# A change to a kernel

A Trainium2 kernel in raw Bass. Each change is traced through the code before it is run; then its result is given, and at the end why.

## The inputs

From the reference program:

~~~python
kernel_name = 'mk_decoder_preln_d2_seqx_r4_845cf4'
~~~

The reference program's inputs, by name, type and shape:

~~~text
x: float32 [8, 112, 512]
ctx_512: float32 [8, 375, 128]
L0_attn_Wq: float32 [512, 2048]
L0_attn_bq: float32 [2048]
L0_attn_Wk: float32 [512, 512]
L0_attn_bk: float32 [512]
L0_attn_Wv: float32 [512, 512]
L0_attn_bv: float32 [512]
L0_attn_Wo: float32 [2048, 512]
L0_attn_bo: float32 [512]
L0_attn_sinks: float32 [32]
L0_xattn_Wq: float32 [2048, 512]
L0_xattn_w_kc_q: float32 [16, 128, 384]
L0_xattn_w_kc_kv: float32 [16, 128, 128]
L0_xattn_W_qr: float32 [16, 384, 64]
L0_xattn_W_kr: float32 [16, 128, 64]
L0_xattn_Wo: float32 [512, 2048]
L0_ffn_w_fc: float32 [2048, 512]
L0_ffn_w_proj: float32 [512, 2048]
L1_attn_Wq: float32 [2048, 512]
L1_attn_Wk: float32 [512, 512]
L1_attn_Wv: float32 [512, 512]
L1_attn_Wo: float32 [512, 2048]
L1_xattn_Wq: float32 [512, 512]
L1_xattn_Wkv_expand: float32 [1024, 128]
L1_xattn_Wout: float32 [512, 512]
L1_ffn_Wg: float32 [2, 512, 8]
L1_ffn_bg: float32 [2, 8]
L1_ffn_Wup: float32 [6, 512, 256]
L1_ffn_bup: float32 [6, 256]
L1_ffn_Wsw: float32 [6, 256, 256]
L1_ffn_bsw: float32 [6, 256]
L1_ffn_Wdn: float32 [6, 256, 512]
L1_ffn_bdn: float32 [6, 512]
L1_ffn_Wsu: float32 [512, 512]
L1_ffn_bsu: float32 [512]
L1_ffn_Wsa: float32 [256, 256]
L1_ffn_bsa: float32 [256]
L1_ffn_Wsd: float32 [512, 512]
L1_ffn_bsd: float32 [512]
~~~

## The kernel

This version passes the check below. Parts that the changes do not touch are left out, as marked.

~~~python
from contextlib import ExitStack
from itertools import islice
import numpy as np
import concourse.bass as bass
from concourse import mybir
F = mybir.dt.float32
R = mybir.dt.float32r
A = mybir.AluOpType
ACT = mybir.ActivationFunctionType
AX = mybir.AxisListType
NB, S, D, L = 8, 112, 512, 375
LP = 384
T = NB * S
P, NT = 128, NB * S // 128
HT = 4 * S
# ... lines 16 to 54 left out
def build(nc, g):
# ... lines 56 to 63 left out
    with ExitStack() as ctx:
# ... lines 65 to 83 left out
        XT = at("XT", [128, 2, 4, T], R, rXT)
        QO = at("QO", [128, 17, 8, S], F, rQO)
# ... lines 86 to 101 left out
        mv = misc("mv", [P, 2, 2])
        rs = misc("rs", [P, 2, 8])
# ... lines 104 to 109 left out
        eps = misc("eps", [128, 4])
# ... lines 111 to 195 left out
        def done(sem, *point, by=1):
            count[sem] = count.get(sem, 0) + by
            assert live[0] or (sem, point) not in value, (sem, point)
            value[sem, point] = count[sem]
            return handle(sem), by
        def landed(sem, *point):
            return done(sem, *point, by=16)
        def upon(sem, *point):
            return handle(sem), value[sem, point] if live[0] else 1
# ... lines 205 to 242 left out
        def round_w(e, k):
# ... lines 244 to 248 left out
            e.activation(slot(k)[:, 0, 0:n], stg[k % NSTG][:, 0:n], ACT.Copy).then_inc(*done("act_w", k))
        def rest_w(e, k):
            n = width(k)
            e.wait_ge(*upon("act_w", k))
            e.tensor_tensor(slot(k)[:, 1, 0:n], stg[k % NSTG][:, 0:n], slot(k)[:, 0, 0:n].bitcast(F),
                            A.subtract).then_inc(*done(*low_part(k)))
# ... lines 255 to 257 left out
        def ln_front(e, tag, t, dst, held=None, mv=mv, rs=rs):
# ... lines 259 to 261 left out
            e.bn_aggr(mv[:, k, :], st6[:, k, 0:1, :].rearrange("p a c -> p (a c)")).then_inc(*done("dve_ln", tag, t, "mv"))
            e.wait_ge(*upon("act_ln", tag, t, "root"))
            e.reciprocal(rs[:, k, 2:3], rs[:, k, 1:2]).then_inc(*done("dve_ln", tag, t, "rstd"))
            if held:
                e.wait_ge(*upon(*held))
            e.wait_ge(*upon("dve_ln", tag, t, "rstd"))
            e.tensor_scalar(dst, x[:, t, :], mv[:, k, 0:1], rs[:, k, 2:3], A.subtract, A.mult).then_inc(*done("dve_ln", tag, t, "xn"))
        def ln_root(e, tag, t):
            e.wait_ge(*upon("dve_ln", tag, t, "mv"))
            e.activation(rs[:, t % 2, 1:2], mv[:, t % 2, 1:2], ACT.Sqrt, bias=eps[:, 0:1], scale=1.0).then_inc(*done("act_ln", tag, t, "root"))
# ... lines 272 to 274 left out
        def ln_hi(e, tag, t, bank):
            e.wait_ge(*upon("pe_ln", tag, t))
            e.activation(XTt(0, t), k4(bank), ACT.Copy).then_inc(*done("act_ln", tag, t, "hi"))
        def ln_lo(e, tag, t, bank):
            e.wait_ge(*upon("act_ln", tag, t, "hi"))
            e.tensor_tensor(XTt(1, t), k4(bank), XTt(0, t).bitcast(F), A.subtract).then_inc(*done("dve_ln", tag, t, "lo"))
# ... lines 281 to 343 left out
        def act_proj0(e):
            e.wait_ge(*upon("dve_p0", "eps", 2))
# ... lines 346 to 368 left out
        def rope0(e, u):
            kind, i, half = units0[u]
# ... lines 371 to 383 left out
        def dve_proj0(e):
            for i, v in enumerate((1e-5, 1e-6, 1e-11)):
                e.memset(eps[:, i:i + 1], v).then_inc(*done("dve_p0", "eps", i))
            e.memset(xn[1][:, 0:128], 0.0).then_inc(*done("dve_p0", "blank"))
            def stats(t):
# ... lines 389 to 392 left out
                e.bn_aggr(mv[:, k, :], st6[:, k, 0:1, :].rearrange("p a c -> p (a c)")).then_inc(*done("dve_ln", "x", t, "mv"))
            def norm(t):
                k = t % 2
                e.wait_ge(*upon("act_ln", "x", t, "root"))
                e.reciprocal(rs[:, k, 2:3], rs[:, k, 1:2]).then_inc(*done("dve_ln", "x", t, "rstd"))
# ... lines 398 to 400 left out
                e.scalar_tensor_tensor(out=xn[k][:, :], in0=x[:, t, :], scalar=mv[:, k, 0:1], in1=rs[:, k, 2:3].to_broadcast([P, D]),
                                       op0=A.subtract, op1=A.mult).then_inc(*done("dve_ln", "x", t, "xn"))
# ... lines 403 to 440 left out
            e.tensor_tensor(skl[:, :], M("sinks", S), skh[:, :].bitcast(F), A.subtract).then_inc(*done("dve_p0", "sinks"))
# ... lines 442 to 445 left out
        def pool_proj0(e):
            def sums(u):
                kind, i, half = units0[u]
                u0, u1, u2, u3 = [rt[u % 2][:, j, :].rearrange("p (b s) -> p b s", b=4) for j in range(4)]
                if kind == "q0":
                    outs = [q_at(half, i // 4, 2 * (i % 4) + ab) for ab in range(2)]
                else:
                    outs = [Kt[:, 2 * i + ab, half * HT:(half + 1) * HT].rearrange("p (b s) -> p b s", b=4) for ab in range(2)]
                e.wait_ge(*upon("dve_p0", u, "b"))
                e.tensor_tensor(outs[0], u0, u1, A.subtract)
# ... lines 456 to 474 left out
        U0, W0, U1 = 32, 16, 16
# ... lines 476 to 487 left out
        def pe_att0(e):
            def scores(w):
# ... lines 490 to 498 left out
                for h in range(4):
                    for ab in range(2):
                        for i in range(4):
                            p = slice(32 * i, 32 * i + 32)
                            last = e.matmul(bank0(i)[:, h, 0:S], QO[p, 1 + w, 2 * h + ab, :],
# ... lines 504 to 518 left out
            def values(u):
# ... lines 520 to 522 left out
                for i in range(2):
                    last = e.matmul(PS[64 * i:64 * i + 64, 6 + u % 2, 0:HT], V[:, b, (kvh + i) * 64:(kvh + i) * 64 + 64],
# ... lines 525 to 548 left out
        def fill_kz(e, stage, b, src, kz):
            for i in range(4):
                p = slice(32 * i, 32 * i + 32)
                last = e.activation(kz[p, :, i, :], src[p, :, b * S:(b + 1) * S], ACT.Copy)
            last.then_inc(*done(stage, "kz", b))
        def act_att0(e):
            def turned(u):
# ... lines 556 to 558 left out
                e.activation(PT[u % 2][:, :, :].rearrange("p (i j) s -> p i j s", i=2), pairv(4),
                             ACT.Copy).then_inc(*done("act_a0", "pt", u))
            def power(u):
# ... lines 562 to 565 left out
                e.activation(Sk[k][:, :, :].rearrange("p (i j) s -> p i j s", i=2), unit0(u), ACT.Exp,
                             scale=0.125).then_inc(*done("act_a0", "exp", u))
            def out(u):
                e.wait_ge(*upon("pe_a0", "pv", u))
                g = 4 * (u % 2)
                e.activation(QO[:, u // 2, g:g + 4, :], psv(6 + u % 2), ACT.Copy).then_inc(*done("act_a0", "o", u))
            e.wait_ge(*upon("pe_ln", "x", NT - 1))
            e.activation(one[:, :], C("ident"), ACT.Copy)
            e.activation(maskR[:, :], C("mask0", S), ACT.Copy).then_inc(*done("act_a0", "mask"))
            for w in range(W0 + 2):
# ... lines 576 to 582 left out
                if w == W0:
                    o_hi(e, "o0", 0)
# ... lines 585 to 588 left out
                if w >= W0:
                    o_hi(e, "o0", 2 * (w - W0) + 1)
                if w > 1:
                    out(2 * w - 3)
                if w > W0:
                    o_hi(e, "o0", 2)
        def dve_att0(e):
# ... lines 596 to 601 left out
            def sums(u):
# ... lines 603 to 606 left out
                e.reciprocal(rc[:, k, :], sm[:, k, :]).then_inc(*done("dve_a0", "rc", u))
# ... lines 608 to 629 left out
                    share(2 * w)
                if w in (2, 3):
                    rest_w(e, piece["o0", w - 1][0])
        def o_src(c, n):
            return QO[:, c // 8:16 + c // 8 - 1:2, c % 8, :] if n == 16 else QO[:, 0:15:2, c, :]
        def o_hi(e, tag, c, n=16):
            if tag == "o0":
                e.wait_ge(*upon("act_a0", "o", 28 + c // 4))
            if tag == "o1":
                e.wait_ge(*upon("act_a1", "o", U1 - 2 + c // 8))
            if c > 3:
                e.wait_ge(*upon(f"pe_{tag}", "c", c - 4))
            e.activation(XT[:, 0, c % 4, :].rearrange("p (b s) -> p b s", b=NB), o_src(c, n),
                         ACT.Copy).then_inc(*done(f"act_{tag}", "hi", c))
        def o_lo(e, tag, c, n=16):
            hi = XT[:, 0, c % 4, :].rearrange("p (b s) -> p b s", b=NB)
# ... lines 646 to 660 stand in the diff
                last.then_inc(*done(f"pe_{tag}", "c", c))
                if c % 2:
                    freed[k] = f"pe_{tag}", "c", c
            for t in range(NT):
                side = beside(t) if beside else ()
                for c in range(n - 4, n):
                    k = piece[kind, c // 2][0]
                    if t == 0:
                        if c % 2 == 0:
                            has_w(e, k)
                        e.wait_ge(*(lows(c) if lows else upon(f"dve_{tag}", "lo", c)))
                    last = o_mm(e, c, n, t, slot(k), c % 2 * 512)
                    if c < n - 1:
                        for _ in islice(side, 3):
                            pass
                last.then_inc(*done(f"pe_{tag}", "t", t))
                for _ in side:
                    pass
                if t:
                    ln_turn(e, ln, t - 1, rows(t - 1), t - 1)
            for c in (n - 3, n - 1):
                freed[piece[kind, c // 2][0]] = f"pe_{tag}", "t", NT - 1
            if not skip_last:
                ln_turn(e, ln, NT - 1, rows(NT - 1), NT - 1)
        def residual(e, tag, t, bank=None):
            e.wait_ge(*upon(f"pe_{tag}", "t", t))
            e.tensor_tensor(x[:, t, :], PS[:, t if bank is None else bank, :], x[:, t, :], A.add).then_inc(*done(f"dve_{tag}", "x", t))
            e.wait_ge(*upon(f"dve_{tag}", "x", t))
        def std_rows(t):
            return xn[t % 2]
        def pe_o0(e):
            def beside(t):
# ... lines 693 to 699 left out
            pe_out(e, "o0", "o0", 16, "lnx", std_rows, upon("act_a0", "o", U0 - 2), skip_last=True, beside=beside)
        def act_o0(e):
            for c in range(12):
                o_hi(e, "o0", c + 4)
# ... lines 704 to 752 left out
        def qx_at(half, h):
            s = 8 * (h // 8) + 4 * half
            return QO[:, s:s + 4, h % 8, :]
# ... lines 756 to 791 left out
        def key_query_out(e, hp):
# ... lines 793 to 795 left out
            e.activation(Cf[hp % 2][:, :], PS[:, 0, 0:128], ACT.Copy).then_inc(*done("act_q", "C", hp))
        def token_query_hi(e, hp):
# ... lines 798 to 800 left out
            e.activation(Mhl[hp % 2][:, 0, :, :], PS[:, 2, :].rearrange("p (k c) -> p k c", k=4),
                         ACT.Copy).then_inc(*done("act_q", "M", hp))
        def token_query_lo(e, hp):
            e.wait_ge(*upon("act_q", "M", hp))
            e.tensor_tensor(Mhl[hp % 2][:, 1, :, :], PS[:, 2, :].rearrange("p (k c) -> p k c", k=4),
                            Mhl[hp % 2][:, 0, :, :].bitcast(F), A.subtract).then_inc(*done("dve_q", "M", hp))
        def key_hi(e, hp):
# ... lines 808 to 811 left out
            e.activation(Krh[hp % 3][:, 0, :], stg[k % NSTG][:, 576:704], ACT.Copy).then_inc(*done("act_q", "K", hp))
        def key_lo(e, hp):
            k = piece["kq", 2 * hp][0]
            e.wait_ge(*upon("act_q", "K", hp))
            e.tensor_tensor(Krh[hp % 3][:, 1, :], stg[k % NSTG][:, 576:704], Krh[hp % 3][:, 0, :].bitcast(F),
                            A.subtract).then_inc(*done("dve_q", "K", hp))
        def pe_q(e):
            def beside(st):
# ... lines 820 to 823 left out
            for st in range(2, 10):
                side = beside(st)
# ... lines 826 to 829 left out
                for half in range(2):
# ... lines 831 to 836 left out
                    for kc in range(4):
                        if hp == 0 and half == 0 and kc == 2:
                            ln_turn(e, "lnx", NT - 1, xn[0], NT - 1)
                        hs = slice(half * HT, (half + 1) * HT)
                        out = PS[:, 3 + half, 0:HT]
                        terms = ((0, 0), (0, 1), (1, 0))
                        for j, (a, c) in enumerate(terms):
                            last = e.matmul(out, Mhl[i][:, a, kc, :], XT[:, c, kc, hs], start=kc == 0 and j == 0,
# ... lines 845 to 853 left out
                for half in range(2):
# ... lines 855 to 861 left out
                    for j, (a, c) in enumerate(((0, 0), (0, 1), (1, 0))):
                        for e_ in range(2):
                            r0 = slice(64 * e_, 64 * e_ + 64)
                            last = e.matmul(PS[:, kbank(half, e_, hp), 0:HT], kr[r0, a, :], qr[r0, c, :], start=j == 0, stop=j == 2)
# ... lines 866 to 870 left out
        def act_q(e):
            for st in range(2, 10):
# ... lines 873 to 877 left out
                if st > 1:
                    hp = st - 2
                    for half in range(2):
# ... lines 881 to 883 left out
                        e.activation(qrh[half][:, 0, :], PS[:, 3 + half, 0:HT], ACT.Copy).then_inc(*done("act_q", "qr", hp, half))
                if st <= 8:
                    token_query_hi(e, st - 1)
                if st > 1:
                    hp = st - 2
                    for half in range(2):
                        h = 2 * hp + 1
                        e.wait_ge(*upon("pe_q", "k", hp, half, 1))
                        e.activation(qx_at(half, h), psv(kbank(half, 1, hp)), ACT.Copy).then_inc(*done("act_q", "o", hp, half))
        def dve_q(e):
            for st in range(2, 10):
                if st < 8:
                    key_lo(e, st)
                if st > 1:
                    hp = st - 2
                    for half in range(2):
                        e.wait_ge(*upon("act_q", "qr", hp, half))
                        e.tensor_tensor(qrh[half][:, 1, :], PS[:, 3 + half, 0:HT], qrh[half][:, 0, :].bitcast(F),
                                        A.subtract).then_inc(*done("dve_q", "qr", hp, half))
# ... lines 903 to 926 left out
        def keys_parts(e, b):
# ... lines 928 to 932 left out
            e.tensor_tensor(kxl[b % 2][:, 0:L], kvT[:, b, :], kxh[b % 2][:, 0:L].bitcast(F), A.subtract).then_inc(*done("pool_x", "k", b))
# ... lines 934 to 937 left out
        def query_parts(e, s, i):
# ... lines 939 to 947 left out
            e.tensor_tensor(qxl[i][:, :], q, qxh[i][:, :].bitcast(F), A.subtract).then_inc(*done("pool_x", "q", s, i))
# ... lines 949 to 1017 left out
        def act_x(e):
            def out(s):
                e.wait_ge(*upon("pe_x", "pv", s))
                e.activation(slot_of(s).rearrange("p (t r q) -> p r t q", t=7, r=4),
                             PS[:, 4:8, 0:224].rearrange("p r (t q) -> p r t q", t=7), ACT.Copy).then_inc(*done("act_x", "o", s))
# ... lines 1023 to 1052 left out
        def dve_x(e):
            for st in range(UX + 2):
                if 0 < st < UX:
                    x_largest(e, st)
                if 0 <= st - 1 < UX:
# ... lines 1058 to 1060 left out
                    e.reciprocal(rx[:, k, 0:n], sx[:, k, 0:n]).then_inc(*done("dve_x", "rx", u))
# ... lines 1062 to 1093 left out
        def ox_src(c, part):
            b0, b1 = ox_batches(c, part)
            return QO[:, 8 * (c // 8) + b0:8 * (c // 8) + b1, c % 8, :]
        def ox_part(hl, c, part):
            b0, b1 = ox_batches(c, part)
            return XT[:, hl, c % 4, :].rearrange("p (b s) -> p b s", b=NB)[:, b0:b1, :]
        def ox_hi(e, c, part=1):
# ... lines 1101 to 1105 left out
            e.activation(ox_part(0, c, part), ox_src(c, part), ACT.Copy).then_inc(*done("act_ox", "hi", c, part))
        def ox_lo(e, c, part=1):
            e.wait_ge(*upon("act_ox", "hi", c, part))
            e.tensor_tensor(ox_part(1, c, part), ox_src(c, part), ox_part(0, c, part).bitcast(F),
                            A.subtract).then_inc(*done("dve_ox", "lo", c, part))
# ... lines 1111 to 1122 left out
        def value_hi(e, j):
# ... lines 1124 to 1126 left out
            e.activation(VX[j % 4][:, 0, :], value_bank(j), ACT.Copy).then_inc(*done("act_ox", "v", j))
        def value_lo(e, j):
            e.wait_ge(*upon("act_ox", "v", j))
            e.tensor_tensor(VX[j % 4][:, 1, :], value_bank(j), VX[j % 4][:, 0, :].bitcast(F),
                            A.subtract).then_inc(*done("dve_ox", "v", j))
# ... lines 1132 to 1135 left out
        def threshold(e):
# ... lines 1137 to 1142 left out
            e.tensor_scalar(gam[:, :, 6], gam[:, :, 5], 1e-6, None, A.add).then_inc(*done("dve_thr", "eps"))
            e.wait_ge(*upon("dve_thr", "eps"))
            e.reciprocal(gam[:, :, 6], gam[:, :, 6]).then_inc(*done("dve_thr", "inv"))
# ... lines 1146 to 1150 left out
        def signs(e, m, j):
            e.wait_ge(*upon("dve_round", m, j))
            e.activation(w_pair(ter, m, j), w_pair(raw, m, j), ACT.Sign, bias=gam[:, m, 7:8], scale=1.0).then_inc(*done("act_sign", m, j))
# ... lines 1154 to 1158 left out
        def quant_sums(e, t):
# ... lines 1160 to 1167 left out
            e.bn_aggr(qmv[:, k, :], q6[:, k, :]).then_inc(*done("dve_fq", "mv", t))
        def quant_center(e, t):
            e.wait_ge(*upon("dve_fq", "mv", t))
            if t > 3:
                e.wait_ge(*upon("pe_fq", t - 4))
            e.activation(xz[t % 4][:, :], x[:, t, :], ACT.Identity, bias=qmv[:, t % 4, 0:1], scale=-1.0).then_inc(*done("act_fq", "z", t))
        def quant_scale(e, t):
# ... lines 1175 to 1178 left out
            e.reciprocal(qrs[:, k, 6:7], qrs[:, k, 4:5]).then_inc(*done("dve_fq", "rmax", t))
            e.wait_ge(*upon("dve_fq", "rmax", t))
            e.wait_ge(*upon("act_fq", "root", t))
            e.reciprocal(qrs[:, k, 2:3], qrs[:, k, 1:2]).then_inc(*done("dve_fq", "r", t))
# ... lines 1183 to 1192 left out
        def quant_lo(e, t):
            e.wait_ge(*upon("act_fq", "hi", t))
            e.tensor_tensor(XTt(1, t), k4(q_bank(t)), XTt(0, t).bitcast(F), A.subtract).then_inc(*done("dve_fq", "lo", t))
        def quant_root(e, t):
            k = t % 4
            e.wait_ge(*upon("dve_fq", "mv", t))
            e.activation(qrs[:, k, 1:2], qmv[:, k, 1:2], ACT.Sqrt, bias=eps[:, 2:3], scale=1.0 + 1e-6).then_inc(*done("act_fq", "root", t))
        def quant_hi(e, t):
            e.wait_ge(*upon("pe_fq", t))
            e.activation(XTt(0, t), k4(q_bank(t)), ACT.Copy).then_inc(*done("act_fq", "hi", t))
# ... lines 1203 to 1209 left out
        def pe_ox(e):
            def product(c, t):
                s = slice(t * P, (t + 1) * P)
                return mm3(e, PS[:, t, :], XT[:, 0, c % 4, s], XT[:, 1, c % 4, s], VX[c % 4][:, 0, :], VX[c % 4][:, 1, :], c == 0,
# ... lines 1214 to 1268 left out
                    ox_lo(e, c + 4)
            for t in range(NT):
                quant_sums(e, t)
                if t:
                    quant_scale(e, t - 1)
                if t > 2:
                    quant_lo(e, t - 3)
        def pool_ox(e):
            for c in range(OX - 2):
                rest_w(e, first_ox + c + 3)
            for t in range(NT):
                quant_clip(e, t)
                quant_osc(e, t)
        def at_step(st):
            return (st if st < NT else None, st - 2 if st >= 2 else None, st - 3 if st >= 3 else None)
        def g_of(t):
# ... lines 1285 to 1290 stand in the diff
                    e.wait_ge(*upon("pool_f", "y", t))
                if c4 == 3:
                    e.wait_ge(*upon("dve_f", "lo", t, 0))
                elif t == 0:
                    e.wait_ge(*upon("dve_fq", "lo", 4 + c4))
                else:
                    e.wait_ge(*upon("dve_f", "lo", t - 1, 3 if c4 == 0 else c4))
                for kc in range(4):
                    o = (c4 * 4 + kc) * 128
                    last = tr(e, PS[:, 4 + c4 % 3, kc * P:(kc + 1) * P], g_of(t)[:, o:o + 128], P)
                last.then_inc(*done("pe_f", "turn", t, c4))
            def product(t, c4):
                e.wait_ge(*upon("dve_f", "lo", t, c4))
                if c4 == 0:
                    e.wait_ge(*(upon("dve_ln", "lnf", t - 1, "lo") if t else upon("act_sign", 1, 6)))
                for kc in range(4):
                    for hl in range(2):
                        last = e.matmul(PS[:, 7, :], YT[c4][:, hl, kc, :], w_rows(ter, 1, c4 * 4 + kc),
                                        start=c4 == 0 and kc == 0 and hl == 0, stop=c4 == 3 and kc == 3 and hl == 1)
                last.then_inc(*done("pe_f", "pj", t, c4))
            e.wait_ge(*upon("act_sign", 0, 7))
            for st in range(NT + 2):
                f, p, r = at_step(st)
                for n in range(4):
                    if f is not None:
# ... lines 1316 to 1319 left out
                        if st:
                            e.wait_ge(*upon("act_f", "g", f - 1, n))
                        for kc in range(4):
                            for hl in range(2):
                                last = e.matmul(PS[:, n, :], XT[:, hl, kc, f * P:(f + 1) * P], w_rows(ter, 0, 4 * kc + n),
                                                start=kc == 0 and hl == 0, stop=kc == 3 and hl == 1)
# ... lines 1326 to 1338 left out
        def act_ffn(e):
            def split(t, c4):
# ... lines 1341 to 1343 left out
                e.activation(YT[c4][:, 0, :, :], k4(4 + c4 % 3), ACT.Copy).then_inc(*done("act_f", "hi", t, c4))
            for st in range(NT + 2):
                f, p, r = at_step(st)
                for n in range(4):
                    if f is not None:
                        e.wait_ge(*upon("pe_f", "fc", f, n))
                        e.wait_ge(*upon("pool_fq", "osc", f))
                        if st > 2 and n == 0:
                            e.wait_ge(*upon("pe_f", "turn", st - 3, 3))
                        e.activation(Gb[st % 3][:, n, :], PS[:, n, :], ACT.Gelu,
                                     scale=osc[:, f, 2:3]).then_inc(*done("act_f", "g", f, n))
                    if late_quant(st, n):
                        quant_hi(e, late_quant(st, n))
                    if p is not None and n != 2:
                        split(p, min(n, 2))
                    if r is not None and n == 2:
                        ln_hi(e, "lnf", r, 7)
                if p is not None:
                    split(p, 3)
                if f is not None:
                    e.wait_ge(*upon("dve_f", "mv", f))
# ... lines 1365 to 1371 stand in the diff
                if st in (4, 5):
                    round_w(e, first_ox + OX + st - 3)
        def dve_ffn(e):
            def split(t, c4):
                e.wait_ge(*upon("act_f", "hi", t, c4))
                e.tensor_tensor(YT[c4][:, 1, :, :], k4(4 + c4 % 3), YT[c4][:, 0, :, :].bitcast(F),
                                A.subtract).then_inc(*done("dve_f", "lo", t, c4))
            def scale(f):
                k = f % 2
                for h in range(2):
                    e.wait_ge(*upon("act_f", "center", f, h))
                    e.tensor_reduce(rs[:, k, 4 + h:5 + h], Gb[f % 3][:, 2 * h:2 * h + 2, :].rearrange("p a c -> p (a c)"), AX.X, A.max,
                                    apply_absolute_value=True).then_inc(*done("dve_f", "max", f, h))
                if f > 1:
                    e.wait_ge(*upon("pool_f", "osc", f - 2))
                e.wait_ge(*upon("dve_f", "max", f, 1))
                e.tensor_scalar(rs[:, k, 6:7], rs[:, k, 4:5], rs[:, k, 5:6], 1.0 / 128.0, A.max, A.mult).then_inc(*done("dve_f", "step", f))
                e.wait_ge(*upon("dve_f", "step", f))
# ... lines 1390 to 1397 stand in the diff
                e.wait_ge(*upon("pe_f", "pj", t, 3))
                e.scalar_tensor_tensor(out=x[:, t, :], in0=PS[:, 7, :], scalar=osc[:, t, 3:4], in1=x[:, t, :],
                                       op0=A.mult, op1=A.add).then_inc(*done("dve_f", "x", t))
                e.wait_ge(*upon("dve_f", "x", t))
                e.bn_stats(st6[:, k, 0, :], x[:, t, :]).then_inc(*done("dve_ln", "lnf", t, "st"))
                e.wait_ge(*upon("dve_ln", "lnf", t, "st"))
                e.bn_aggr(mvl[:, k, :], st6[:, k, 0:1, :].rearrange("p a c -> p (a c)")).then_inc(*done("dve_ln", "lnf", t, "mv"))
                if t > 1:
                    e.wait_ge(*upon("pe_ln", "lnf", t - 2))
                e.wait_ge(*upon("act_ln", "lnf", t, "root"))
                e.reciprocal(rsl[:, k, 2:3], rsl[:, k, 1:2]).then_inc(*done("dve_ln", "lnf", t, "rstd"))
                e.wait_ge(*upon("dve_ln", "lnf", t, "rstd"))
                e.tensor_scalar(xn[k][:, :], x[:, t, :], mvl[:, k, 0:1], rsl[:, k, 2:3], A.subtract, A.mult).then_inc(*done("dve_ln", "lnf", t, "xn"))
            quant_scale(e, NT - 1)
            for st in range(NT + 2):
                f, p, r = at_step(st)
                for n in range(4):
                    if late_quant(st, n):
                        quant_lo(e, late_quant(st, n))
                    if f is not None:
                        e.wait_ge(*upon("act_f", "g", f, n))
                        e.bn_stats(st6[:, f % 2, n, :], Gb[st % 3][:, n, :]).then_inc(*done("dve_f", "st", f, n))
# ... lines 1420 to 1423 left out
                if f is not None:
                    e.wait_ge(*upon("dve_f", "st", f, 3))
                    e.bn_aggr(mv[:, f % 2, :], st6[:, f % 2, 0:4, :].rearrange("p a c -> p (a c)")).then_inc(*done("dve_f", "mv", f))
                if p is not None:
                    split(p, 3)
                if f is not None:
                    scale(f)
                if p is not None:
                    norm(p)
        def pool_ffn(e):
            for t in range(NT):
                k = t % 2
                e.wait_ge(*upon("dve_f", "q", t))
                e.tensor_scalar(g_of(t), g_of(t), 128.0, -128.0, A.min, A.max).then_inc(*done("pool_f", "y", t))
                e.wait_ge(*upon("dve_f", "r", t))
                e.tensor_scalar(osc[:, t, 3:4], rs[:, k, 2:3], rs[:, k, 6:7], gam[:, 1, 5:6], A.mult, A.mult).then_inc(*done("pool_f", "osc", t))
                if t in (4, 5):
                    rest_w(e, first_ox + OX + t - 3)
        units1 = ([("q1", i, e_, h) for h in (0, 1) for i in range(2) for e_ in range(2)]
                  + [(kind, i, e_, h) for kind, a, n in (("q1", 2, 8), ("k1", 0, 2)) for i in range(a, n)
                     for e_ in range(2) for h in range(2)])
        ends1 = {u: piece[kind, i][0] for u, (kind, i, e_, h) in enumerate(units1)}
        ends1 = {k: u for u, k in ends1.items()}
        ended1 = {u: k for k, u in ends1.items()}
        def project(e, w, col, half, bank):
            for kc in range(4):
                o = kc * 256 + col
                last = mm3(e, PS[:, bank, 0:HT], w[:, 0, o:o + 128], w[:, 1, o:o + 128],
                           XT[:, 0, kc, half * HT:(half + 1) * HT], XT[:, 1, kc, half * HT:(half + 1) * HT], kc == 0, kc == 3)
            return last
        def unit1(e, u):
            kind, i, e_, half = units1[u]
            k = piece[kind, i][0]
            if e_ == 0 and (u < 4 or u > 7 and half == 0):
                has_w(e, k)
            if u == 0:
                e.wait_ge(*upon("act_f", "g", NT - 1, 3))
# ... lines 1461 to 1478 left out
        def product_v1(e, vh, b):
# ... lines 1480 to 1483 left out
            for kc in range(4):
                o = kc * 256
                last = mm3(e, PS[0:S, b, 0:256], XT[:, 0, kc, b * S:(b + 1) * S], XT[:, 1, kc, b * S:(b + 1) * S],
# ... lines 1487 to 1490 left out
        def copy_v1(e, vh, b):
            e.wait_ge(*upon("pe_v1", vh, b))
            e.activation(V[:, b, vh * 256:(vh + 1) * 256], PS[0:S, b, 0:256], ACT.Copy).then_inc(*done("act_v1", vh, b))
        def act_proj1(e):
            ln_hi(e, "lnf", NT - 1, 7)
            for k in range(piece["q1", 3][0], piece["o1", 1][0]):
# ... lines 1497 to 1499 left out
            round_w(e, piece["o1", 1][0])
# ... lines 1501 to 1513 left out
        def pool_proj1(e):
            for u, (kind, i, e_, half) in enumerate(units1):
                u0, u1 = [rt[u % 2][:, j, :].rearrange("p (b s) -> p b s", b=4) for j in range(2)]
                if kind == "q1":
                    h = 2 * i + e_
                    out = q_at(half, h // 8, h % 8)
                else:
                    out = Kt[:, 2 * i + e_, half * HT:(half + 1) * HT].rearrange("p (b s) -> p b s", b=4)
# ... lines 1522 to 1525 left out
            rest_w(e, piece["o1", 1][0])
        def bank1(u):
            return 2 if u in (12, 14) else 6
        def pe_att1(e):
            e.wait_ge(*upon("pool_p1", len(units1) - 1))
            e.wait_ge(*upon("act_v1", 1, 3))
            for st in range(U1 + 4):
                if st < U1:
# ... lines 1534 to 1536 left out
                    for i in range(2):
                        for j in range(4):
                            last = e.matmul(PS[0:S, bank + i, j * S:(j + 1) * S], QO[:, 1 + st, 4 * i + j, :],
# ... lines 1540 to 1545 left out
                if 0 <= st - 3 < U1:
# ... lines 1547 to 1549 left out
                if 0 <= st - 4 < U1:
                    u = st - 4
                    e.wait_ge(*upon("act_a1", "pt", u))
                    if u > 12:
                        e.wait_ge(*upon("act_a1", "o", u - 2))
                    elif u == 12:
                        e.wait_ge(*upon("dve_a1", "sub", U1 - 1))
                    elif u:
                        e.wait_ge(*upon("act_a1", "o", u - 1))
                    else:
                        e.wait_ge(*upon("act_v1", 1, 7))
                    for i in range(2):
                        gk = 2 * (u % 2) + i
                        last = e.matmul(PS[:, bank1(u) + i, 0:HT], V[:, u // 2, gk * 128:gk * 128 + 128], PT[u % 2][:, 4 * i:4 * i + 4, :],
# ... lines 1564 to 1572 left out
        def turned8(e, tag, u):
# ... lines 1574 to 1576 left out
            e.activation(PT[u % 2][:, :, :].rearrange("p (i j) s -> p i j s", i=2), pairv(4),
                         ACT.Copy).then_inc(*done(f"act_{tag}", "pt", u))
        def sum8(e, tag, u):
            k = u % 4
            e.wait_ge(*upon(f"act_{tag}", "exp", u))
            e.tensor_reduce(sm[:, k, :], Sb[k][:, :, :], AX.X, A.add).then_inc(*done(f"dve_{tag}", "sum", u))
            e.wait_ge(*upon(f"dve_{tag}", "sum", u))
            e.reciprocal(rc[:, k, :], sm[:, k, :]).then_inc(*done(f"dve_{tag}", "rc", u))
        def share8(e, tag, u):
            k = u % 4
            e.wait_ge(*upon(f"dve_{tag}", "rc", u))
            e.tensor_tensor(Sb[k][:, :, :], Sb[k][:, :, :], b8(rc[:, k, :]), A.mult).then_inc(*done(f"pool_{tag}", "p", u))
        def act_att1(e):
            for st in range(U1 + 4):
                if 0 <= st - 3 < U1:
                    turned8(e, "a1", st - 3)
                if st < U1:
                    k = st % 4
                    e.wait_ge(*upon("dve_a1", "sub", st))
                    e.activation(Sb[k][:, :, :], Sb[k][:, :, :], ACT.Exp, scale=128.0 ** -0.5).then_inc(*done("act_a1", "exp", st))
                if 0 < st < 4:
                    copy_v1(e, 1, 3 + st)
                if st == 3:
                    copy_v1(e, 1, 7)
                if st == 7:
                    round_w(e, piece["o1", 2][0])
                if 0 <= st - 4 < U1:
                    u = st - 4
# ... lines 1605 to 1612 stand in the diff
            for st in range(U1 + 1):
                if st < U1:
                    k, bank = st % 4, 2 * (st % 2)
                    sb4 = Sb[k][:, :, :].rearrange("p (i j) s -> p i j s", i=2)
                    e.wait_ge(*upon("pe_a1", "sc", st))
                    e.tensor_reduce(mx[:, k, :], pairv(bank), AX.X, A.max).then_inc(*done("dve_a1", "max", st))
                    if st > 3:
                        e.wait_ge(*upon("pe_a1", "tr", st - 4))
                    e.wait_ge(*upon("dve_a1", "max", st))
                    for i in range(2):
                        last = e.tensor_tensor(sb4[:, i], psv(bank + i, 0, S), b8(mx[:, k, 4 * i:4 * i + 4], 4), A.subtract)
# ... lines 1624 to 1630 stand in the diff
                share8(e, "a1", u)
                if u == 7:
# ... lines 1633 to 1639 stand in the diff
                o_hi(e, "o1", c + 4)
                if c % 2 and c < 11:
                    round_w(e, o1 + c // 2 + 3)
                if c == 6:
                    e.wait_ge(*upon("sp_kc"))
                    e.wait_ge(*upon("pe_a1", "pv", U1 - 1))
                    e.activation(KC[:, 0, :, :], kc_[:, :, :], ACT.Copy).then_inc(*done("act_o1", "kc"))
            k = piece["kv2", 0][0]
            e.wait_ge(*upon("dve_o1", "lo", 15))
            e.wait_ge(*upon(f"sp_stg{k % NSTG}", k))
            e.activation(W2[:, 0, :], stg[k % NSTG][:, :], ACT.Copy).then_inc(*done("act_kv2"))
            for t in range(NT):
                if t == NT - 1:
                    round_w(e, o1 + 10)
                ln_root(e, "ln2", t)
                if t:
                    ln_hi(e, "ln2", t - 1, t - 1)
                if t == 1:
                    round_w(e, o1 + 9)
        def dve_o1(e):
            for c in range(12):
                o_lo(e, "o1", c + 4)
                if c == 6:
                    e.wait_ge(*upon("act_o1", "kc"))
                    e.tensor_tensor(KC[:, 1, :, :], kc_[:, :, :], KC[:, 0, :, :].bitcast(F), A.subtract).then_inc(*done("dve_o1", "kc"))
            for t in range(NT):
                residual(e, "o1", t)
                ln_front(e, "ln2", t, xn[t % 2][:, :], ("pe_ln", "ln2", t - 2) if t > 1 else None)
                if t:
                    ln_lo(e, "ln2", t - 1, t - 1)
        def pool_o1(e):
            o1 = piece["o1", 0][0]
            for k in range(o1 + 3, o1 + 8):
# ... lines 1673 to 1675 left out
            e.tensor_tensor(W2[:, 1, :], stg[k % NSTG][:, :], W2[:, 0, :].bitcast(F), A.subtract).then_inc(*done("pool_kv2"))
            freed[k] = ("pool_kv2",)
            for k in range(o1 + 9, o1 + 11):
# ... lines 1679 to 1687 left out
        def query2_out(e, u, bank):
            half, i, e_ = u // 4, u // 2 % 2, u % 2
            e.wait_ge(*upon("pe_q2", "q", u))
            e.activation(Q2[:, 4 * half:4 * half + 4, 2 * i + e_, :], psv(bank), ACT.Copy).then_inc(*done("act_q2", u))
        def key2(e, c, half, bank):
            mm3(e, PS[:, bank, 0:HT], W2[:, 0, c * 128:(c + 1) * 128], W2[:, 1, c * 128:(c + 1) * 128],
# ... lines 1694 to 1701 left out
        def pe_q2(e):
            e.wait_ge(*upon("pool_kv2"))
            e.wait_ge(*upon("dve_o1", "kc"))
            for c in range(4):
                if c:
                    e.wait_ge(*upon("dve_ln", "ln2", K_BANK[c], "lo"))
                key2(e, c, 0, K_BANK[c])
            for b in range(2):
                e.wait_ge(*upon("dve_ln", "ln2", 3 + b, "lo"))
                value2(e, b, 3 + b)
            for u in range(4):
                e.wait_ge(*upon("act_q2", "k", u))
                query2(e, u, Q_BANK[u])
                if u == 0:
                    ln_turn(e, "ln2", NT - 1, xn[0], NT - 1)
        def act_q2(e):
            for c in range(4):
                e.wait_ge(*upon("pe_q2", "k", c, 0))
                e.activation(K2[:, c, 0:HT], PS[:, K_BANK[c], 0:HT], ACT.Copy).then_inc(*done("act_q2", "k", c))
            query2_out(e, 0, Q_BANK[0])
            ln_hi(e, "ln2", NT - 1, NT - 1)
# ... lines 1723 to 1725 left out
        def dve_q2(e):
            value2_out(e, 0, 3)
            value2_out(e, 1, 4)
            ln_lo(e, "ln2", NT - 1, NT - 1)
# ... lines 1730 to 1733 left out
        def pe_att2(e):
            def scores(w):
                for i in range(4):
                    if w:
                        e.wait_ge(*upon("act_a2", "exp", 2 * w - 2 + i // 2))
                    e.matmul(PS[0:S, i, 0:HT], one[0:S, 0:S], maskR[:, :].unsqueeze(1).to_broadcast([S, 4, S]), start=True,
# ... lines 1740 to 1747 left out
            def less(u):
                e.wait_ge(*upon("dve_a2", "mx", u))
                for i in range(2):
                    last = e.matmul(PS[0:S, 2 * (u % 2) + i, 0:HT], one[0:S, 0:S], r4(nmr[:, u % 4, 4 * i:4 * i + 4], S),
                                    start=False, stop=True, skip_group_check=True)
                last.then_inc(*done("pe_a2", "sub", u))
            def values(w):
                e.wait_ge(*upon("act_a2", "pt", 2 * w + 1))
                e.wait_ge(*(upon("dve_a2", "lo", w - 1) if w else upon("dve_ln", "ln2", NT - 1, "lo")))
# ... lines 1757 to 1762 left out
            def ahead(w):
                if w < 4:
                    if w:
                        e.wait_ge(*upon("dve_q2", "v" if w == 3 else "k", *((2,) if w == 3 else (w - 1, 1))))
                    else:
                        e.wait_ge(*upon("act_q2", 1))
                        e.wait_ge(*upon("dve_ln", "ln2", NT - 1, "lo"))
# ... lines 1770 to 1825 left out
        def parts2(hl, w):
            return XT[:, hl, :, w * S:(w + 1) * S]
        def act_att2(e):
            def power(u):
# ... lines 1830 to 1832 left out
                e.activation(Sb[u % 4][:, :, :].rearrange("p (i j) s -> p i j s", i=2), pairv(2 * (u % 2)), ACT.Exp,
                             scale=float(np.float32(1.0) / np.sqrt(np.float32(32.0)))).then_inc(*done("act_a2", "exp", u))
            def turned(u):
# ... lines 1836 to 1838 left out
                e.activation(PT[u % 2][:, :, :].rearrange("p (i j) s -> p i j s", i=2), pairv(4),
                             ACT.Copy).then_inc(*done("act_a2", "pt", u))
            def hi(w):
                e.wait_ge(*upon("pe_a2", "pv", w))
                e.activation(parts2(0, w), psv(6), ACT.Copy).then_inc(*done("act_a2", "hi", w))
            e.wait_ge(*upon("pe_ln", "ln2", NT - 1))
            e.activation(maskR[:, :], C("mask1", S), ACT.Copy).then_inc(*done("act_a2", "mask"))
# ... lines 1846 to 1870 left out
        def dve_att2(e):
# ... lines 1872 to 1875 left out
            for w in range(NB + 2):
# ... lines 1877 to 1894 left out
                if w < 4:
                    e.wait_ge(*upon("pe_q2", "k", w, 1))
                    e.tensor_copy(K2[:, w, HT:2 * HT], PS[:, FILL, 0:HT]).then_inc(*done("dve_q2", "k", w, 1))
                elif w < 8:
                    value2_out(e, w, FILL)
                if w > 1:
                    e.wait_ge(*upon("act_a2", "hi", w - 2))
                    e.tensor_tensor(parts2(1, w - 2), psv(6), parts2(0, w - 2).bitcast(F),
                                    A.subtract).then_inc(*done("dve_a2", "lo", w - 2))
# ... lines 1904 to 1936 left out
        def stats2(e, t):
# ... lines 1938 to 1940 left out
            e.bn_aggr(m, s6).then_inc(*done("dve_ln", "lne", t, "mv"))
        def norm2(e, t):
            s6, m, r = stat(t)
            e.wait_ge(*upon("act_ln", "lne", t, "root"))
            e.reciprocal(r[:, 2:3], r[:, 1:2]).then_inc(*done("dve_ln", "lne", t, "rstd"))
            e.wait_ge(*upon("dve_ln", "lne", t, "rstd"))
            e.tensor_scalar(RES[:, t, :], x[:, t, :], m[:, 0:1], r[:, 2:3], A.subtract, A.mult).then_inc(*done("dve_ln", "lne", t, "xn"))
        def root2(e, t):
            s6, m, r = stat(t)
            e.wait_ge(*upon("dve_ln", "lne", t, "mv"))
            e.activation(r[:, 1:2], m[:, 1:2], ACT.Sqrt, bias=eps[:, 0:1], scale=1.0).then_inc(*done("act_ln", "lne", t, "root"))
# ... lines 1952 to 1996 left out
        def pe_moe(e):
# ... lines 1998 to 2047 left out
            def logits(it, half):
# ... lines 2049 to 2057 left out
                last.then_inc(*done("pe_g", "rows", it, half))
            def logits_turn(it):
                for half in range(2):
                    e.wait_ge(*upon("act_g", "rows", it, half))
# ... lines 2062 to 2109 left out
        def act_moe(e):
            def up(G, h):
                n = EXPERTS[G % 8]
                for ch in range(2):
# ... lines 2114 to 2116 left out
                    e.activation(half_of(Hh[:, 0, ch, :], h), PS[:, 2 * h + ch, 0:HT], ACT.Identity,
                                 bias=M("bup")[:, 2 * n + ch:2 * n + ch + 1], scale=1.0).then_inc(*done("act_m", "h", G, h, ch))
            def sw(G, h):
                n = EXPERTS[G % 8]
                for ch in range(2):
                    e.wait_ge(*upon("pe_m", "sw", G, h, ch))
                    e.activation(GG[h][:, ch, :], PS[:, 4 + ch, 0:HT], ACT.Silu, bias=M("bsw")[:, 2 * n + ch:2 * n + ch + 1],
                                 scale=1.0).then_inc(*done("act_m", "silu", G, h, ch))
                for ch in range(2):
# ... lines 2126 to 2128 left out
                    e.activation(half_of(Ph[G % 2][:, 0, ch, :], h), PR[h][:, ch, :], ACT.Copy).then_inc(*done("act_m", "p", G, h, ch))
# ... lines 2130 to 2132 left out
            def hi(t):
                e.wait_ge(*upon("pe_ln", "lnm", t))
                e.activation(XTt(0, t), k4(4 + t % 2), ACT.Copy).then_inc(*done("act_ln", "lnm", t, "hi"))
            for G in range(16):
# ... lines 2137 to 2141 left out
                if G % 8 == 2:
                    for j in range(2):
                        n = (4, 3)[j] * P
                        e.wait_ge(*upon("pe_g", "wT", G // 8, j))
                        e.activation(wT[:, j * 512:j * 512 + n], PS[0:24, 6 + j, 0:n], ACT.Copy).then_inc(*done("act_g", "wT", G // 8, j))
                up(G, 1)
                if G == 0:
                    e.wait_ge(*upon("sp_again", 1))
                    e.activation(bias3[:, :], M("bdn", 24), ACT.Copy).then_inc(*done("act_g", "bias"))
                next_w(up_piece(G))
                sw(G, 0)
                if G % 8 == 0:
                    for half in range(2):
                        e.wait_ge(*upon("pe_g", "rows", G // 8, half))
                        e.activation(lg[:, half, :], PS[:, 6 + half, 0:HT], ACT.Copy).then_inc(*done("act_g", "rows", G // 8, half))
                sw(G, 1)
                next_w(sw_piece(G))
                if G % 8 == 1:
                    e.wait_ge(*upon("dve_g", "gw", G // 8))
                    e.activation(gw3[:, :, 0:8], gw[:, :, :], ACT.Copy).then_inc(*done("act_g", "first", G // 8))
                if G % 8:
                    next_w(dn_piece(G - 1))
                if G % 8 == 1:
                    e.wait_ge(*upon("pool_g", "rest", G // 8))
                    e.activation(gw3[:, :, 16:24], gw[:, :, :], ACT.Copy).then_inc(*done("act_g", "again", G // 8))
# ... lines 2167 to 2176 left out
        def dve_moe(e):
            def gate(it, part):
# ... lines 2179 to 2190 left out
                if part == 2:
# ... lines 2192 to 2200 left out
                    e.reciprocal(g2, g1).then_inc(*done("dve_g", "rsum", it))
# ... lines 2202 to 2217 left out
                e.tensor_tensor(gw[:, :, :], gt[:, :, :], gs[:, :, 0:1].to_broadcast([P, NT, 8]), A.subtract).then_inc(*done("dve_g", "sub", it))
                e.tensor_tensor(c1[:, :, :, :], gj, gi, A.is_gt).then_inc(*done("dve_g", "gr", it))
                e.tensor_tensor(c2[:, :, :, :], gj, gi, A.is_equal).then_inc(*done("dve_g", "eq", it))
            def up(G, h):
                n = EXPERTS[G % 8]
                for ch in range(2):
                    e.wait_ge(*upon("act_m", "h", G, h, ch))
                    e.scalar_tensor_tensor(out=half_of(Hh[:, 1, ch, :], h), in0=PS[:, 2 * h + ch, 0:HT],
                                           scalar=M("bup")[:, 2 * n + ch:2 * n + ch + 1], in1=half_of(Hh[:, 0, ch, :], h).bitcast(F),
                                           op0=A.add, op1=A.subtract).then_inc(*done("dve_m", "h", G, h, ch))
# ... lines 2228 to 2234 left out
            def rest(G, h):
                for ch in range(2):
                    e.wait_ge(*upon("act_m", "p", G, h, ch))
                    e.tensor_tensor(half_of(Ph[G % 2][:, 1, ch, :], h), PR[h][:, ch, :],
                                    half_of(Ph[G % 2][:, 0, ch, :], h).bitcast(F), A.subtract).then_inc(*done("dve_m", "p", G, h, ch))
# ... lines 2240 to 2255 left out
            def lo(t):
                e.wait_ge(*upon("act_ln", "lnm", t, "hi"))
                e.tensor_tensor(XTt(1, t), k4(4 + t % 2), XTt(0, t).bitcast(F), A.subtract).then_inc(*done("dve_ln", "lnm", t, "lo"))
            def bias():
                e.wait_ge(*upon("act_g", "bias"))
                e.tensor_reduce(third[:, 0:1], C("ident", 24)[:, 16:24], AX.X, A.add).then_inc(*done("dve_g", "third"))
                e.tensor_tensor(brest[:, :], M("bdn", 24), bias3[:, :].bitcast(F), A.subtract).then_inc(*done("dve_g", "brest"))
# ... lines 2263 to 2301 left out
        def pool_moe(e):
# ... lines 2303 to 2305 left out
            for G in range(16):
# ... lines 2307 to 2310 left out
                if G % 8 == 1:
                    e.wait_ge(*upon("act_g", "first", G // 8))
                    e.tensor_tensor(gw3[:, :, 8:16], gw[:, :, :], gw3[:, :, 0:8].bitcast(F), A.subtract).then_inc(*done("pool_g", "rest", G // 8))
# ... lines 2314 to 2321 left out
        def sync(e):
            flat = g["x"].rearrange("b s d -> (b s) d")
            def rows(t):
# ... lines 2325 to 2410 left out
            e.wait_ge(*upon("pe_a1", "pv", U1 - 1))
# ... lines 2412 to 2487 left out
def lay_out(I):
    f = np.float32
    where, _ = stream_plan()
    st = np.zeros((len(where), 128, PW), f)
# ... lines 2492 to 2524 left out
    o1 = I["L1_attn_Wo"].T.reshape(16, 128, 512)
# ... lines 2526 to 2579 left out
~~~

## The check

Each version is built for the chip and then run in the instruction-level simulator with its race detector on. The run must end, and the outputs must be finite and agree with the reference within bounds. A version can fail by a data race, a semaphore race, a deadlock, NaN or inf, wrong values, a read of memory that it has not written, or a refusal by the build. The simulator fills memory that was never written with NaN and refuses most reads of bytes that still belong to an earlier tile. The race detector takes semaphore waits and drains, with what follows from them, as order. Queue order serves between TensorE's matmuls and transposes, except in the row-tile case below; on another engine it does not order a compute instruction's write after an earlier compute instruction's read, whatever the distance. It also counts as data races, when nothing orders them, two engines on one PSUM bank and 32-partition quadrant, reads included; two matmuls from different row tiles of one tiling mode into one bank and quadrant; and two Pool instructions in which different Q7 cores both read or both write the same 16 partitions, the cores being counted from each operand's start partition. A wait on an engine's compute instruction covers its earlier compute instructions. Most reads of SBUF or PSUM bytes last written under another tensor's name are refused, padding included.

## Change 1, to the kernel above

~~~diff
--- before.py
+++ after.py
@@ -646,15 +646,28 @@
             e.wait_ge(*upon(f"act_{tag}", "hi", c))
             e.tensor_tensor(XT[:, 1, c % 4, :].rearrange("p (b s) -> p b s", b=NB), o_src(c, n), hi.bitcast(F),
                             A.subtract).then_inc(*done(f"dve_{tag}", "lo", c))
+        def half_rows(hl, half):
+            return XT[:, hl, 0, half * HT:(half + 1) * HT].rearrange("p (b s) -> p b s", b=4)
+        def half_src(half):
+            return QO[:, 1 + 8 * half:8 + 8 * half:2, 0, :]
+        def o1_hi(e, half):
+            e.wait_ge(*upon("act_a1", "o", 6 + 8 * half))
+            e.activation(half_rows(0, half), half_src(half), ACT.Copy).then_inc(*(done("act_o1", "hi", 0) if half else done("act_o1", "early")))
+        def o1_lo(e, half):
+            e.wait_ge(*(upon("act_o1", "hi", 0) if half else upon("act_o1", "early")))
+            e.tensor_tensor(half_rows(1, half), half_src(half), half_rows(0, half).bitcast(F),
+                            A.subtract).then_inc(*(done("dve_o1", "lo", 0) if half else done("dve_o1", "early")))
         def o_mm(e, c, n, t, w, o):
             return mm3(e, PS[:, t, :], XT[:, 0, c % 4, t * P:(t + 1) * P], XT[:, 1, c % 4, t * P:(t + 1) * P],
                        w[:, 0, o:o + 512], w[:, 1, o:o + 512], c == 0, c == n - 1)
-        def pe_out(e, tag, kind, n, ln, rows, held, skip_last=False, lows=None, beside=None):
+        def pe_out(e, tag, kind, n, ln, rows, held, skip_last=False, lows=None, beside=None, early=None):
             for c in range(n - 4):
                 k = piece[kind, c // 2][0]
                 w = has_w(e, k) if c % 2 == 0 else slot(k)
-                e.wait_ge(*upon(f"dve_{tag}", "lo", c))
+                e.wait_ge(*(early if early and c == 0 else upon(f"dve_{tag}", "lo", c)))
                 for t in range(NT):
+                    if early and c == 0 and t == 3:
+                        e.wait_ge(*upon(f"dve_{tag}", "lo", c))
                     if c == 0 and t == NT - 1:
                         e.wait_ge(*held)
                     last = o_mm(e, c, n, t, w, c % 2 * 512)
@@ -1285,6 +1298,8 @@
             return Gb[t % 3][:, :, :].rearrange("p a c -> p (a c)")
         def late_quant(st, n):
             return {(0, 1): 4, (0, 3): 5, (1, 1): 6}.get((st, n))
+        def roots_at(st):
+            return () if st == 0 else (0, 1) if st == 1 else (st,)
         def pe_ffn(e):
             def turn(t, c4):
                 if c4 == 0:
@@ -1365,7 +1380,8 @@
                     for h in range(2):
                         g = Gb[f % 3][:, 2 * h:2 * h + 2, :]
                         e.activation(g, g, ACT.Identity, bias=mv[:, f % 2, 0:1], scale=-1.0).then_inc(*done("act_f", "center", f, h))
-                    e.activation(rs[:, f % 2, 1:2], mv[:, f % 2, 1:2], ACT.Sqrt, bias=eps[:, 1:2], scale=1.0).then_inc(*done("act_f", "root", f))
+                    for t in roots_at(st):
+                        e.activation(rs[:, t % 2, 1:2], mv[:, t % 2, 1:2], ACT.Sqrt, bias=eps[:, 1:2], scale=1.0).then_inc(*done("act_f", "root", t))
                 if p is not None:
                     e.wait_ge(*upon("dve_ln", "lnf", p, "mv"))
                     e.activation(rsl[:, p % 2, 1:2], mvl[:, p % 2, 1:2], ACT.Sqrt, bias=eps[:, 0:1], scale=1.0).then_inc(*done("act_ln", "lnf", p, "root"))
@@ -1390,8 +1406,9 @@
                 e.reciprocal(rs[:, k, 7:8], rs[:, k, 6:7]).then_inc(*done("dve_f", "rstep", f))
                 e.wait_ge(*upon("dve_f", "rstep", f))
                 e.tensor_scalar(g_of(f), g_of(f), rs[:, k, 7:8], -1.0, A.mult, A.mult).then_inc(*done("dve_f", "q", f))
-                e.wait_ge(*upon("act_f", "root", f))
-                e.reciprocal(rs[:, k, 2:3], rs[:, k, 1:2]).then_inc(*done("dve_f", "r", f))
+                for t in roots_at(f):
+                    e.wait_ge(*upon("act_f", "root", t))
+                    e.reciprocal(rs[:, t % 2, 2:3], rs[:, t % 2, 1:2]).then_inc(*done("dve_f", "r", t))
             def norm(t):
                 k = t % 2
                 e.wait_ge(*upon("pool_f", "osc", t))
@@ -1605,8 +1622,10 @@
                     e.wait_ge(*upon("pe_a1", "pv", u))
                     e.activation(QO[:, u, :, :].rearrange("p (i j) s -> p i j s", i=2), pairv(bank1(u), 128),
                                  ACT.Copy).then_inc(*done("act_a1", "o", u))
+                if st == U1 + 1:
+                    o1_hi(e, 0)
                 if st == U1 + 2:
-                    o_hi(e, "o1", 0)
+                    o1_hi(e, 1)
             for c in range(1, 4):
                 o_hi(e, "o1", c)
         def dve_att1(e):
@@ -1624,7 +1643,9 @@
                     last.then_inc(*done("dve_a1", "sub", st))
                 if st:
                     sum8(e, "a1", st - 1)
-            for c in range(4):
+            for half in range(2):
+                o1_lo(e, half)
+            for c in range(1, 4):
                 o_lo(e, "o1", c)
         def pool_att1(e):
             for u in range(U1):
@@ -1633,7 +1654,7 @@
                     rest_w(e, piece["o1", 2][0])
         def pe_o1(e):
             e.wait_ge(*upon("act_a1", "o", U1 - 2))
-            pe_out(e, "o1", "o1", 16, "ln2", std_rows, upon("act_a1", "o", U1 - 1), skip_last=True)
+            pe_out(e, "o1", "o1", 16, "ln2", std_rows, upon("act_a1", "o", U1 - 1), skip_last=True, early=upon("dve_o1", "early"))
         def act_o1(e):
             o1 = piece["o1", 0][0]
             for c in range(12):
~~~

### Trace

1. The diff, in order.
 - New helpers `half_rows`, `half_src`, `o1_hi`, `o1_lo`: they split chunk 0 of the layer-1 output projection into two halves of 4 batches. They touch XT parts 0 and 1, QO, and semaphores `act_a1`, `act_o1`, `dve_o1`.
 - `pe_out`: new argument `early`. For c == 0 the first wait becomes `early`, and at t == 3 the full `lo` 0 is awaited.
 - `roots_at(st)`: () at 0, (0, 1) at 1, else (st,).
 - `act_ffn`: the Sqrt into `rs[:, t % 2, 1:2]` now runs per `roots_at(st)`.
 - `dve_ffn.scale`: the wait on `root` and the reciprocal into `rs[:, t % 2, 2:3]` run per `roots_at(f)`.
 - `act_att1`: `o1_hi(e, 0)` at st 17, and `o1_hi(e, 1)` at st 18 in place of `o_hi(e, "o1", 0)`.
 - `dve_att1`: `o1_lo` for both halves, then `o_lo` for c = 1..3.
 - `pe_o1`: passes `early=upon("dve_o1", "early")`.

2. Which QO slots does the helper read? `return QO[:, 1 + 8 * half:8 + 8 * half:2, 0, :]` gives slots 1, 3, 5, 7 for half 0, and 9, 11, 13, 15 for half 1. The replaced call read `o_src(0, 16)`, which is `QO[:, 0:15:2, 0, :]`: slots 0, 2, ..., 14. Both forms have 4 slots per half, so shapes agree with `half_rows` (b=4, S=112) and nothing is refused on shape.

3. Is the odd set perhaps the right one? Layer 1 writes `QO[:, u, :, :]` for u = 0..15 and multiplies by `V[:, u // 2, ...]` with `gk = 2 * (u % 2) + i`. So u // 2 is the batch and the parity of u is the head group. Chunk c takes parity c // 8, and `o_hi` agrees: its wait is `U1 - 2 + c // 8`, unit 14 for c < 8 and 15 for c >= 8. Chunk 0 needs even slots. The new wait `6 + 8 * half` (6 and 14) also fits even slots 0..6 and 8..14. The helper therefore reads head 8's data for head 0. Left alone, that gives wrong values.

4. When is slot 15 written relative to these reads? In `act_att1` unit u = st - 4 is output at stage st, so `o` 14 is at st 18 and `o` 15 at st 19. `o1_hi(e, 1)` is at the end of st 18, after `o` 14. It waits on `("act_a1", "o", 14)` only and reads slot 15 before its output exists. Slot 15 then still holds queries: `scores` at st 14 read `QO[:, 1 + st]` = slot 15. It was written under the name QO, so this is no NaN and no foreign tile; the value is stale.

5. Does anything order that read before the write at st 19? The write waits on `("pe_a1", "pv", 15)`. On PE, `values` 15 waits on `("act_a1", "pt", 15)` and, being u > 12, on `("act_a1", "o", 13)`. `turned8` 15 runs at st 18 before `o1_hi(1)`, and `o` 13 is from st 17. Neither follows the half-1 read. So ACT's own write of slot 15 comes after its earlier read with only queue order between them, and the check does not accept queue order there.

6. The DVE read is plainer. `o1_lo(e, 1)` waits on `("act_o1", "hi", 0)`, which `o1_hi(1)` increments at st 18, then reads `half_src(1)` including slot 15. ACT's next stage writes all of `QO[:, 15, :, :]` after `pv` 15, with no printed wait on `dve_o1`. DVE has no wait on `o` 15 before this read: `sum8` 15 waits on `exp` 15, which is earlier. Bytes `QO[:, 15, 0, :]` are thus read by DVE and written by ACT with no order either way. The Trainium skill says the engines are independent and synchronize only through semaphores, so this is a data race.

7. Half 0: slots 1, 3, 5, 7 under a wait on unit 6. Is slot 7 ordered after its write? ACT wrote it at st 11. Later ACT waits such as `pv` 13 at st 17 follow PE's wait on `o` 11, which covers `o` 7. That read is ordered, though its values belong to the wrong head.

8. `pe_out` with `early`: tiles t = 0..2 read XT columns 0..383, and half 0 covers 0..447. Tile 3 reads 384..511 and waits for `lo` 0 first. Columns are covered. Banks: `pe_o1` first waits on `o` 14, and t = 6 (bank 6, used by unit 15) still waits on `held`, `o` 15. This closes. The DVE order `early`, `lo` 0, then `lo` 1..3 is consistent with the counts. With `early` None, `o0` is unchanged.

9. Roots. At ACT st 0 there is no Sqrt; at st 1 there are roots 0 and 1, after the wait on `("dve_f", "mv", 1)`, which covers `mv` 0. Could `bn_aggr` for f = 2 overwrite `mv[:, 0]` before root 0 reads it? DVE runs `scale(1)` first, which waits on `root` 0 and 1. Closed.
 - ACT root 2 writes `rs[:, 0, 1:2]` after `mv` 2, which follows DVE's reciprocal for 0.
 - `scale(2)` waits on `("pool_f", "osc", 0)` before it rewrites `rs[:, 0, 6:7]` and `[2:3]`.

10. Is there a cycle from the late `r` 0? Pool does y 0, waits on `r` 0 from `scale(1)`, then osc 0 and y 1. `scale(1)` needs centers and roots of st 1, and no printed wait makes these depend on y 1. `norm(0)` needs osc 0 at DVE st 2, after `scale(1)`. At st 6 the pattern is (6,), so r 6 exists. No deadlock shows in the printed lines; PE's own schedule in lines 1326 to 1338 is left out.

11. Weighing. The root change and the early wait close. The odd start in `half_src` has two effects: wrong heads, certain in value, and the unordered access to slot 15 in steps 5 and 6, which holds on every schedule because no wait connects the accesses. With the race detector on, the race is met in attention 1, before any output is compared. The forecast is a data race on QO slot 15, with wrong values as the fallback.

Verdict before the run: it fails with a data race (chance of passing: 2 in 100).

### Result

The version failed with a data race.

~~~text
RaceCondition: Single-core race (core 0)
WRITE(QO_51) without proper synchronization with prior op READ(QO_51) which is DVE instruction #1082, but this WRITE is only synchronized with DVE instructions through #1080.
Prior Instruction I-15359 : DVE TensorTensor wait:S[act_o1]>=2 out=[dt.float32r@XT_50_set+4032:[[7168, 128], [1, 448]]] in=[dt.float32@QO_51_set+8064:[[15232, 128], [1792, 4], [1, 112]], dt.float32@XT_50_set+448:[[7168, 128], [1, 448]]] op=AluOpType.subtract  update:S[dve_o1]++1
Current Instruction I-12293 : ACT Activation wait:S[pe_a1]>=48 out=[dt.float32@QO_51_set+13440:[[15232, 128], [1, 896]]] in=[dt.float32@PS_set+3072:[[4096, 128], [512, 2], [1, 448]], 0, 1, 0] func=ActivationFunctionType.Copy  update:S[act_a1]++1
~~~

## Trying a fix

Steps 2 and 6 found it: `half_src(1)` reads odd slots 9 to 15, so `o1_lo(e, 1)` (DVE, `act_o1` >= 2) reads QO slot 15, which ACT's `o` 15 (`pe_a1` >= 48, offset 13440 = 15 x 896) overwrites unordered. Chunk 0 needs even slots, already complete under the printed waits.

~~~diff
--- before.py
+++ after.py
@@ -650,5 +650,5 @@
             return XT[:, hl, 0, half * HT:(half + 1) * HT].rearrange("p (b s) -> p b s", b=4)
         def half_src(half):
-            return QO[:, 1 + 8 * half:8 + 8 * half:2, 0, :]
+            return QO[:, 8 * half:7 + 8 * half:2, 0, :]
         def o1_hi(e, half):
             e.wait_ge(*upon("act_a1", "o", 6 + 8 * half))
~~~

The halves become slots 0, 2, 4, 6 and 8, 10, 12, 14, exactly `o_src(0, 16)`. Waits on `o` 6 and `o` 14 cover their writes, and `o` 15 touches none of them. Shapes and semaphore counts stay the same. The remaining risk is a second fault hidden so far, in the early XT write or in the roots, whose printed waits close; left-out PE lines leave a little doubt. Chance of passing: 92 in 100.

The patched version passed the check.

The pass confirms the slot range as the fault and shows no second one in the early XT write or the roots; the patched version was not run on a chip. The patch cures the fault: chunk 0 reads its own head group and never touches slot 15. It gives up nothing of the change and adds no wait. The change's other hunks passed together, none tested alone.

## Why change 1 failed

In SBUF, a read may stand beside a later write with no order between them only while their bytes are disjoint. Before the change, `o_src(0, 16)` took slots 0, 2, ..., 14 under a wait on unit 14, so unit 15's copy never met chunk 0's reads.

A chip would be harmed: chunk 0 would multiply wrong data on any timing, and the Trainium skill's overview calls unsynchronized concurrent access to the same memory a real hazard. Not run.

The trace in hindsight. The forecast was right, with the right pair. Steps 2 to 4 decided it by listing slots and stages, and step 6 named the reported pair; recounted, these steps hold. Step 5's pair, both accesses on ACT, is not in this message, so whether the detector would report it too is not shown. Wrong values from step 3 are also not shown by a run, but follow from the parity of u in `gk = 2 * (u % 2) + i`. The root changes of steps 9 and 10 stand unaltered in the patched version, which settles that doubt for the check; step 10 had left the PE schedule open.

To carry over. When a strided copy is split into halves, list the slots each half reads and compare them with the unsplit slice and with the unit its wait names; an off-by-one start can reach a slot written only after that wait.
